# A change to a kernel

A Trainium2 kernel in raw Bass. Each change is traced through the code before it is run; then its result is given, and at the end why.

## The inputs

From the reference program:

~~~python
kernel_name = 'mk_prb_d2_jaxref_r4_c920f0'
~~~

The reference program's inputs, by name, type and shape:

~~~text
L0_attn_x: float32 [8, 512, 256]
L0_attn_W_in: float32 [1024, 256]
L0_attn_conv_w: float32 [512, 1, 4]
L0_attn_conv_b: float32 [512]
L0_attn_W_xproj: float32 [48, 512]
L0_attn_W_dt: float32 [512, 16]
L0_attn_b_dt: float32 [512]
L0_attn_A_log: float32 [512, 16]
L0_attn_D_param: float32 [512]
L0_attn_W_out: float32 [256, 512]
L0_ffn_w_gate: float32 [704, 256]
L0_ffn_w_up: float32 [704, 256]
L0_ffn_w_down: float32 [256, 704]
L1_attn_w_qkv: float32 [768, 256]
L1_attn_b_qkv: float32 [768]
L1_attn_w_out: float32 [256, 256]
L1_attn_b_out: float32 [256]
L1_ffn_wqkv: float32 [2, 256, 1536]
L1_ffn_q_scale: float32 [2, 64]
L1_ffn_k_scale: float32 [2, 64]
L1_ffn_wo: float32 [2, 512, 256]
L1_ffn_ln_g: float32 [2, 256]
L1_ffn_ln_b: float32 [2, 256]
L1_ffn_w1: float32 [2, 256, 1364]
L1_ffn_b1: float32 [2, 1364]
L1_ffn_w2: float32 [2, 682, 256]
L1_ffn_b2: float32 [2, 256]
~~~

## The kernel

This version passes the check below. Parts that the changes do not touch are left out, as marked.

~~~python
from contextlib import ExitStack
import numpy as np
import concourse.bass as bass
from concourse import mybir
ALU = mybir.AluOpType
ACT = mybir.ActivationFunctionType
F32 = mybir.dt.float32
BF16 = mybir.dt.bfloat16
U32 = mybir.dt.uint32
AX = mybir.AxisListType
P = 128
EXPONENT = 0x7F800000
# ... lines 13 to 17 left out
    def at(self, it, k):
        assert 0 <= k <= self.per, (k, self.per)
        return it * self.per + k + 1
# ... lines 21 to 25 left out
        self.sem, self.s, self.eng, self.it, self.k = sem, sem.s, eng, 0, 0
    def turn(self, it):
        self.it, self.k = it, 0
    def at(self, k):
        return self.sem.at(self.it, k)
# ... lines 31 to 40 left out
def fp4_steps(dve, st, src, out, blk, work, p, n):
    g = n // 16
    amax, scale, inv = blk[0:p, 0, 0:g], blk[0:p, 1, 0:g], blk[0:p, 2, 0:g]
# ... lines 44 to 62 left out
def fp4_part(dve, st, rows, blk, work, p, n, part):
    g = n // 16
    amax, scale, inv = blk[0:p, 0, 0:g], blk[0:p, 1, 0:g], blk[0:p, 2, 0:g]
# ... lines 66 to 80 left out
def mamba_and_fp4_ffn(nc, io, W, x1_dram, bc_dram, NB):
    T, D, DI, NS, R, I = 512, 256, 512, 16, 16, 704
    TT, DC, IC = T // P, D // P, DI // P
# ... lines 84 to 86 left out
    GROUPS = NS // NG
# ... lines 88 to 92 left out
    XQ, TURN_XQ, TAKE_XQ = [11, 15, 18], 29, 30
# ... lines 94 to 115 left out
    with ExitStack() as ctx:
# ... lines 117 to 126 left out
        cols = sb("cols", [P, 3, IC])
# ... lines 128 to 162 left out
        ps_t = ctx.enter_context(nc.psum_tensor("ps_t", [P, 512], F32))
        ps_o = ps_t[:, :].rearrange("p (t d) -> p t d", t=2)
# ... lines 165 to 180 left out
        w_turned = ctx.enter_context(nc.semaphore("a_w_turned"))
        w_copied = ctx.enter_context(nc.semaphore("a_w_copied"))
        w_steps = S("a_w_steps", 3 * (FP4_STEPS + 1), "dve")
        s_zero = ctx.enter_context(nc.semaphore("a_zeroed"))
        s_aneg = ctx.enter_context(nc.semaphore("a_negA"))
# ... lines 186 to 234 left out
        stored = W["a_stored"]
        sems["sp"].append(stored)
# ... lines 237 to 254 left out
        def _(sp):
# ... lines 256 to 300 left out
            def tail(b):
                sp.wait_ge(x1_ready.s, x1_ready.at(b, 2))
                sp.dma_start(x1_dram[b].rearrange("(t p) d -> p t d", p=P), xr[:, :, :]).then_inc(stored.s, 16)
# ... lines 304 to 308 left out
            def body(b, prev, more, more2):
                for s in range(-2, SCANS):
# ... lines 311 to 328 left out
                    if s == STORE + 2:
                        sp.wait_ge(stored.s, stored.at(b, 0))
# ... lines 331 to 344 left out
        def _(pool):
# ... lines 346 to 357 left out
            def prepare(n, s):
                if s == NORM[0]:
                    pool.wait_ge(x_steps.s, x_steps.at(n, 2 * TT + 1))
                    pool.wait_ge(xn_ready.s, xn_ready.at(n, 0))
                    pool.tensor_tensor(veps[:, :], mv[:, :, 1], eps[:, :], ALU.add).then_inc(g_steps.s, 1)
# ... lines 363 to 366 left out
                for t in range(TT):
                    if s == NORM[t] and (not isinstance(n, int) or n not in (0, NB)):
                        pool.tensor_scalar(xn[:, t, :], xn[:, t, :], mv[:, t, 0:1], rstd[:, t:t + 1],
                                           ALU.subtract, ALU.mult).then_inc(xn_ready.s, 1)
# ... lines 371 to 383 left out
            def add_delta(m, c):
                pool.wait_ge(soft.s, soft_at(m, "ln", c))
                pool.tensor_tensor(delta[:, c, :], delta[:, c, :], xin[:, c, 3:], ALU.add).then_inc(delta_ready.s, 1)
            def weigh_u(b, c):
                pool.tensor_tensor(du[:, c % 2, :], delta[:, c, :], u[:, c, :], ALU.mult).then_inc(du_ready.s, 1)
# ... lines 389 to 442 left out
        def _(dve):
# ... lines 444 to 456 left out
            def negative():
                dve.wait_ge(s_aneg, 1 + 5 * IC)
                dve.tensor_scalar(a_neg[:, :, :], a_neg[:, :, :], -1.0, None, ALU.mult).then_inc(s_aneg, 1)
            def normalise(n):
                dve.wait_ge(g_steps.s, g_steps.at(n, 2))
                for t in range(TT):
                    dve.tensor_scalar(xn[:, t, :], xn[:, t, :], mv[:, t, 0:1], rstd[:, t:t + 1],
                                      ALU.subtract, ALU.mult).then_inc(xn_ready.s, 1)
# ... lines 465 to 470 left out
            def prepare(n, s):
# ... lines 472 to 481 left out
                if s in XQ:
                    part = XQ.index(s)
# ... lines 484 to 491 left out
            def gate_y(b, c):
# ... lines 493 to 498 left out
                dve.tensor_tensor(y[:, c, :], ps_y[:, :], z[:, c, :], ALU.mult).then_inc(y_ready.s, 1)
            def ffn(b, s, prev, more):
                for t in range(TT):
                    begin = (HIDDEN if more else HIDDEN_L)[t]
                    if begin <= s < begin + 3:
                        rows, blk = h[:, HB[t], :], blk_h[:, HB[t], :, :]
                        if s == begin:
# ... lines 506 to 513 left out
                            dve.tensor_tensor(rows.rearrange("p (a n) -> p a n", a=2), ps_p[:, :, 0:HALF],
                                              sg[:, :].rearrange("p (a n) -> p a n", a=2), ALU.mult).then_inc(h_ready.s, 1)
                            dve.wait_ge(h_ready.s, h_ready.at(b, t + 1))
                        part = s - begin
# ... lines 518 to 537 left out
            def body(b, prev, more):
                flat = lambda ap: ap.rearrange("p n t -> p (n t)")
                for s in range(SCANS):
# ... lines 541 to 555 left out
                    dve.tensor_tensor(tile, h_all, bcC[:, s % ROWS, :, :], ALU.mult).then_inc(weighed.s, 1)
            batches(dve, first, body, tail)
        @block.scalar
        def _(act):
# ... lines 560 to 577 left out
            def softplus(m, c):
# ... lines 579 to 583 left out
                act.activation(xin[:, c, 3:], ps_t[:, :], ACT.Abs, bias=cols[:, 1, c:c + 1]).then_inc(soft.s, 1)
                act.activation(delta[:, c, :], ps_t[:, :], ACT.Relu, bias=cols[:, 1, c:c + 1]).then_inc(soft.s, 1)
# ... lines 586 to 604 left out
            def prepare(n, s):
# ... lines 606 to 623 left out
                for c in range(IC):
                    if s == U[c]:
# ... lines 626 to 634 left out
                        act.activation(to, ps_p[:, c % 2, :], ACT.Silu, bias=cols[:, 0, c:c + 1]).then_inc(u_ready.s, 1)
# ... lines 636 to 668 left out
            def take_x1(b, i):
                act.wait_ge(x1_sum.s, x1_sum.at(b, i + 1))
                act.activation(xr[:, 2 * i:2 * i + 2, :], ps_o, ACT.Copy).then_inc(x1_ready.s, 1)
# ... lines 672 to 685 left out
            def ffn(b, s, more):
                take_half(b, s, 0, more)
                if s == (TAKE_SUM if more else TAKE_SUM_L):
                    act.wait_ge(ffn_sum.s, ffn_sum.at(b, 1))
                    act.activation(xr[:, 0:2, :], ps_o, ACT.Copy).then_inc(ffn_ready.s, 1)
# ... lines 691 to 699 left out
            def first(n):
# ... lines 701 to 704 left out
                for c in range(IC):
# ... lines 706 to 709 left out
                    act.activation(u[:, c, :], X_BANKS[c], ACT.Silu, bias=cols[:, 0, c:c + 1]).then_inc(u_ready.s, 1)
# ... lines 711 to 718 left out
                for c in range(3):
                    act.wait_ge(dt_proj.s, dt_proj.at(n, c + 1))
                    act.activation(xin[:, c, 3:], DT_BANKS[c], ACT.Abs, bias=cols[:, 1, c:c + 1]).then_inc(soft.s, 1)
                    act.activation(delta[:, c, :], DT_BANKS[c], ACT.Relu, bias=cols[:, 1, c:c + 1]).then_inc(soft.s, 1)
# ... lines 723 to 1044 left out
def sparse_weights(W):
    D, DC = 256, 2
    w, at = W["gate_up"], 0
# ... lines 1048 to 1054 left out
def load_sparse_weights(eng, io, W):
    D = 256
    w_qkv, w_o, v_bias, o_bias, qk_bias, head_mask = sparse_weights(W)
# ... lines 1058 to 1064 left out
def block_sparse_attention(nc, io, W, x1_dram, xn_dram, base_dram, NB):
    T, D, NH, HD = 512, 256, 16, 16
    TT, DC, G = T // P, D // P, 4
    PARTS = [[(0, 0)], [(0, 1), (0, 2)], [(0, 3), (1, 3)], [(1, 0)], [(1, 1), (1, 2)]]
    QUADS, GROUPS, SLOTS = 5, 10, 3
    with ExitStack() as ctx:
# ... lines 1071 to 1075 left out
        w_qkv, w_o, v_bias, o_bias, qk_bias, head_mask = sparse_weights(W)
        xn, res = W["rows"], W["sum"]
        pair_mask = sb("b_pair_mask", [P, 2])
        row_mask = sb("b_row_mask", [P, 2])
        sixteenths = sb("b_sixteenths", [P, 8])
        ones_row = sb("b_ones_row", [P, 2])
        swap = sb("b_swap", [P, G, 2, HD])
# ... lines 1083 to 1086 left out
        xb = sb("b_xb", [P, TT, D])
# ... lines 1088 to 1100 left out
        o_num = sb("b_o_num", [P, T])
        o_den = sb("b_o_den", [P, T])
        num = sb("b_num", [P, T])
        den = sb("b_den", [P, T])
        inv = sb("b_inv", [P, T])
        oT = sb("b_oT", [P, DC, T])
        ps_s = ctx.enter_context(nc.psum_tensor("b_ps_s", [P, 4, 512], F32))
        ps_t = ctx.enter_context(nc.psum_tensor("b_ps_t", [P, 3, 512], F32))
        ps_o = ctx.enter_context(nc.psum_tensor("b_ps_o", [P, 512], F32))
        s_w = W["b_weights"]
        s_const = ctx.enter_context(nc.semaphore("b_const"))
        s_mask = ctx.enter_context(nc.semaphore("b_mask"))
# ... lines 1113 to 1134 left out
        xb_ready = S("b_xb", 1, "pool")
# ... lines 1136 to 1143 left out
        pv_done = S("b_pv", DC * QUADS, "pe")
        first_out = S("b_first_out", DC, "act")
        o_ready = S("b_o_ready", DC, "pool")
        out_parts = S("b_out_parts", DC, "dve")
        inv_ready = S("b_inv_ready", DC, "dve")
        inv_swapped = S("b_inv_swapped", DC, "pe")
        oT_ready = S("b_oT_ready", DC, "dve")
        out_done = S("b_out", 1, "pe")
        res_ready = S("b_res_ready", 1, "dve")
        xn_stored = S("b_xn_stored", 16, "sp")
        stored = W["b_stored"]
        sems["sp"].append(stored)
        x_in = S("b_x_in", 16, "sp")
        xb_in = S("b_xb_in", 16, "sp")
        v_steps = S("b_v_steps", TT, "dve")
        ticks = S("b_ticks", 1, "dve")
        mv_ready = S("b_mv", TT, "dve")
        g_steps = S("b_g_steps", 1, "pool")
        rstd_ready = S("b_rstd", 1, "pool")
        done_ahead = (x_in, v_steps, ticks, mv_ready, g_steps, rstd_ready, xn_ready, v_proj, v_taken)
        CONSTANTS, MASKS = 8, 3
        block = ctx.enter_context(nc.Block())
        def rows(g):
            return slice(32 * g, 32 * g + 32)
        def query_heads(k):
            return (0, 1) if k % 2 == 0 else (2, 3)
        def key_heads(k):
            return (2, 3) if k % 2 == 0 else (0, 1)
        def pair_of(m, k):
            return (1, 1, 0, 1, 0, 1, 0, 1, 0, 1)[k] if m else (1, 1, 1, 0, 1, 0, 1, 1, 0, 1)[k]
# ... lines 1174 to 1186 left out
        def _(sp):
# ... lines 1188 to 1195 left out
            def load_xb(n):
                sp.wait_ge(res_ready.s, res_ready.at(n, 0))
                sp.dma_start(xb[:, :, :], tiles(x1_dram[n])).then_inc(xb_in.s, 16)
            def put_rows(b):
                sp.wait_ge(res_ready.s, res_ready.at(b, 1))
                sp.dma_start(tiles(base_dram[b]), res[:, :, :]).then_inc(stored.s, 16)
# ... lines 1202 to 1227 left out
        def _(pool):
# ... lines 1229 to 1231 left out
            pool.memset(sixteenths[:, :], 0.0).then_inc(s_const, 1)
            pool.memset(swap[:, :, :, :], 0.0).then_inc(s_const, 1)
            pool.wait_ge(s_const, 2)
            pool.affine_select(out=sixteenths[:, :], in_=sixteenths[:, :], compare_op=ALU.not_equal, fill=1.0,
                               base=0, pattern=[[-HD, 8]], channel_multiplier=1).then_inc(s_const, 1)
            for f in range(2):
                pool.affine_select(out=swap[:, :, f, :], in_=swap[:, :, f, :], compare_op=ALU.not_equal, fill=1.0,
                                   base=-HD * (1 - f), pattern=[[-2 * HD, G], [-1, HD]], channel_multiplier=1)\
                    .then_inc(s_const, 1)
            pool.memset(negmax[:, :, :, :], 0.0).then_inc(s_const, 1)
# ... lines 1242 to 1244 left out
            last.then_inc(s_const, 1)
            pool.memset(mhalf[:, :], -0.5)
            pool.memset(eps[:, :], LN_EPS).then_inc(s_const, 1)
            pool.wait_ge(s_const, CONSTANTS)
            pool.wait_ge(s_w, 16 * 6)
            pool.wait_ge(s_mask, MASKS)
            def root(n):
                pool.wait_ge(mv_ready.s, mv_ready.at(n, TT))
                pool.tensor_tensor(veps[:, :], mv[:, :, 1], eps[:, :], ALU.add).then_inc(g_steps.s, 1)
                pool.wait_ge(g_steps.s, g_steps.at(n, 1))
                pool.tensor_tensor(rstd[:, :], veps[:, :], mhalf[:, :], ALU.pow).then_inc(rstd_ready.s, 1)
            def add_bias(n):
                pool.wait_ge(xb_in.s, xb_in.at(n, 16))
                pool.tensor_tensor(xb[:, :, :], xb[:, :, :], bc(o_bias[:, :].unsqueeze(1), [P, TT, D]), ALU.add)\
                    .then_inc(xb_ready.s, 1)
            def mask(n, m, e, uses, b):
# ... lines 1261 to 1264 left out
                pool.tensor_scalar(ka[:, m, e, :], raw[:, 1, :], row_mask[:, e:e + 1], ones_row[:, e:e + 1],
                                   ALU.mult, ALU.add).then_inc(masked.s, 1)
# ... lines 1267 to 1273 left out
            def place_v(n, m):
                pool.wait_ge(v_taken.s, v_taken.at(n, 1))
                pool.wait_ge(pv_done.s, pv_done.at(n, 0) if m else pv_done.at(n, 0) - QUADS)
                add_v_bias(m)
            def part_out(b, m):
                pool.wait_ge(first_out.s, first_out.at(b, m + 1))
                pool.wait_ge(out_parts.s, out_parts.at(b, m))
                pool.tensor_tensor(o_num[:, :], o_raw[:, :], bc(row_mask[:, 0:1], [P, T]), ALU.mult)
                pool.tensor_scalar(o_den[:, :], o_raw[:, :], row_mask[:, 1:2], None, ALU.mult).then_inc(o_ready.s, 1)
# ... lines 1283 to 1310 left out
        def _(dve):
# ... lines 1312 to 1314 left out
            dve.wait_ge(s_const, CONSTANTS)
            dve.tensor_tensor(pair_mask[:, :], head_mask[:, 0:2], head_mask[:, 2:4], ALU.add).then_inc(s_mask, 1)
# ... lines 1317 to 1319 left out
            dve.tensor_scalar(row_mask[:, :], pair_mask[:, :], 4.0, None, ALU.mult).then_inc(s_mask, 1)
# ... lines 1321 to 1331 left out
            def norm(n):
                dve.wait_ge(rstd_ready.s, rstd_ready.at(n, 1))
                dve.wait_ge(xn_stored.s, xn_stored.at(n, 0))
                for t in range(TT):
                    dve.tensor_scalar(xn[:, t, :], x_sb[:, t, :], mv[:, t, 0:1], rstd[:, t:t + 1],
                                      ALU.subtract, ALU.mult).then_inc(xn_ready.s, 1)
# ... lines 1338 to 1354 left out
            def add_maxima(n, m):
                dve.wait_ge(max_turned.s, max_turned.at(n, m + 1))
                dve.wait_ge(masked.s, masked.at(n, 2 * m + 2))
                for e in range(2):
                    dve.scalar_tensor_tensor(qa[:, m, e, :], ps_s[:, 0, :], ones_row[:, e:e + 1], qa[:, m, e, :],
                                             ALU.mult, ALU.add).then_inc(qa_ready.s, 1)
            def take_second_out(b, m):
                dve.wait_ge(pv_done.s, pv_done.at(b, m * QUADS + QUADS))
                dve.wait_ge(o_ready.s, o_ready.at(b, m + 1))
                dve.wait_ge(oT_ready.s, oT_ready.at(b, m))
                dve.scalar_tensor_tensor(num[:, :], ps_o[:, :], row_mask[:, 1:2], o_num[:, :], ALU.mult, ALU.add)
                dve.scalar_tensor_tensor(den[:, :], ps_o[:, :], row_mask[:, 0:1], o_den[:, :], ALU.mult, ALU.add)\
                    .then_inc(out_parts.s, 1)
            def invert(b, m, part):
                cols = slice(part * P, (part + 1) * P)
                if part == 0:
                    dve.wait_ge(out_parts.s, out_parts.at(b, m + 1))
                    dve.wait_ge(inv_swapped.s, inv_swapped.at(b, m))
                last = dve.reciprocal(inv[:, cols], den[:, cols])
                if part == 3:
                    last.then_inc(inv_ready.s, 1)
            def divide(b, m):
                dve.wait_ge(inv_swapped.s, inv_swapped.at(b, m + 1))
                dve.wait_ge(out_done.s, out_done.at(b, 0))
                dve.tensor_tensor(oT[:, m, :], num[:, :], ps_s[:, 0, :], ALU.mult).then_inc(oT_ready.s, 1)
            def take_v(n):
                dve.wait_ge(v_proj.s, v_proj.at(n, 1))
                dve.wait_ge(v_ready.s, v_ready.at(n, 0))
                dve.tensor_copy(v_rows[:, :, :], ps_s[:, 0:2, :].rearrange("p a (t d) -> p (a t) d", t=2)).then_inc(v_taken.s, 1)
            def add_rows(b):
                dve.wait_ge(xb_ready.s, xb_ready.at(b, 1))
                dve.wait_ge(stored.s, stored.at(b, 0))
                dve.wait_ge(out_done.s, out_done.at(b, 1))
                dve.tensor_tensor(res[:, :, :], ps_s[:, 0:2, :].rearrange("p a (t d) -> p (a t) d", t=2), xb[:, :, :], ALU.add)\
                    .then_inc(res_ready.s, 1)
# ... lines 1390 to 1408 left out
            def body(b, prev, more, more2):
                n = b + 1
                for k in range(GROUPS):
                    half(b, 0, k, more)
                    if prev:
                        if k == 0:
                            take_second_out(b - 1, 1)
                        if 2 <= k <= 5:
                            invert(b - 1, 1, k - 2)
                        if k == 7:
                            divide(b - 1, 1)
                    if k == 8:
                        add_maxima(b, 1)
                    if prev and k == 9:
                        add_rows(b - 1)
                for k in range(GROUPS):
                    half(b, 1, k, more)
                    if k == 0:
                        take_second_out(b, 0)
                    if 1 <= k <= 4:
                        invert(b, 0, k - 1)
                    if k == 7:
                        divide(b, 0)
                    if more and k == 5:
                        take_v(n)
                    if more2 and k == 6:
                        statistics(n + 1)
                    if more and k == 8:
                        add_maxima(n, 0)
# ... lines 1438 to 1448 stand in the diff
            seed(act, sems["act"], done_ahead)
            def take_x(n, h, b, use):
                k, half = h // 2, slice(256 * (h % 2), 256 * (h % 2) + 256)
                act.wait_ge(filled.s, used(b, use))
                act.activation(xT[:, k, half], bank(use)[:, 0:256], ACT.Copy).then_inc(emptied.s, 1)
# ... lines 1454 to 1467 left out
            def pt_free(b, m, i, prev):
                if i == 0 and (m or prev):
                    act.wait_ge(pv_done.s, pv_done.at(b, m * QUADS) - 1)
                if i == 1:
                    act.wait_ge(pv_done.s, pv_done.at(b, m * QUADS))
                if i == 3:
                    act.wait_ge(pv_done.s, pv_done.at(b, m * QUADS + 1))
                if i == 4:
                    act.wait_ge(pv_done.s, pv_done.at(b, m * QUADS + 2))
            def take_first_out(b, m):
                act.wait_ge(pv_done.s, pv_done.at(b, m * QUADS + 3))
                act.wait_ge(o_ready.s, o_ready.at(b, m))
                act.activation(o_raw[:, :], ps_o[:, :], ACT.Copy).then_inc(first_out.s, 1)
# ... lines 1481 to 1507 left out
        def _(pe):
# ... lines 1509 to 1521 left out
            def project_qk(n, m, keys, b, use, x_use):
                if keys == 0:
                    pe.wait_ge(emptied.s, used(b, x_use))
                free(b, use)
                at = (DC * keys + m) * P
                for k in range(DC):
                    last = pe.matmul(bank(use), w_qkv[:, k, at:at + P], xT[:, k, :], start=(k == 0), stop=(k == DC - 1))
                last.then_inc(filled.s, 1)
            def project_v(n, ts):
                for t in ts:
                    for k in range(DC):
                        last = pe.matmul(ps_s[:, t // 2, t % 2 * D:t % 2 * D + D], xT[:, k, t * P:(t + 1) * P],
                                         w_qkv[:, k, 2 * D:3 * D], start=(k == 0), stop=(k == DC - 1))
                if ts[-1] == TT - 1:
                    last.then_inc(v_proj.s, 1)
# ... lines 1537 to 1571 left out
            def turn_maxima(n, m):
                pe.wait_ge(max_ready.s, max_ready.at(n, m * GROUPS + GROUPS))
                for t in range(TT):
                    last = pe.transpose(ps_s[:, 0, t * P:(t + 1) * P], negmax[:, m, t, :], ident[:, :])
                last.then_inc(max_turned.s, 1)
            def weigh(b, m, i, uses, b_used):
                pe.wait_ge(emptied.s, used(b_used, uses["p", m, 2 * i + 1, 1]))
                if i == 0:
                    pe.wait_ge(v_ready.s, v_ready.at(b, m + 1))
                    pe.wait_ge(out_parts.s, out_parts.at(b, m))
# ... lines 1582 to 1586 left out
                for n, (q, c) in enumerate(work):
                    e, blk = PARTS[q][c]
                    w = T // len(PARTS[q])
                    for g in range(G):
                        last = pe.matmul(attended(ps_o[rows(g), :], blk), v[:, blk, 8 * m + 2 * g + e, :],
                                         shaped(pt[:, q % SLOTS, g, c * w:(c + 1) * w], blk),
                                         start=(i in (0, 3) and n == 0), stop=(i in (2, 4) and n == len(work) - 1),
                                         skip_group_check=True)
                last.then_inc(pv_done.s, 1)
            def swap_inverse(b, m):
                pe.wait_ge(inv_ready.s, inv_ready.at(b, m + 1))
                pe.matmul(ps_s[:, 0, :], swap[:, :, :, :].rearrange("p g f d -> p (g f d)"), inv[:, :], start=True, stop=True)\
                    .then_inc(inv_swapped.s, 1)
            def project_out(b):
                pe.wait_ge(oT_ready.s, oT_ready.at(b, DC))
                for t in range(TT):
                    for k in range(DC):
                        last = pe.matmul(ps_s[:, t // 2, t % 2 * D:t % 2 * D + D], oT[:, k, t * P:(t + 1) * P], w_o[:, k, :],
                                         start=(k == 0), stop=(k == DC - 1))
                last.then_inc(out_done.s, 1)
            def first():
# ... lines 1608 to 1614 stand in the diff
                    if k >= 2:
                        pe.wait_ge(max_ready.s, max_ready.at(0, k - 1))
                    score(0, 0, k, k % 2)
                    if k in (1, 3):
# ... lines 1619 to 1624 stand in the diff
                pe.wait_ge(max_ready.s, max_ready.at(0, GROUPS + 1))
                score(0, 1, 1, 1)
            def body(b, prev, more, more2):
                n = b + 1
                uses = USES if more else LAST
                for k in range(GROUPS):
# ... lines 1631 to 1643 left out
                    if k == 8:
                        if prev:
                            pe.wait_ge(oT_ready.s, oT_ready.at(b, 0))
# ... lines 1647 to 1649 left out
                    if more:
                        for h in turned_at(0, k):
                            turn_x(n, h, b, uses["x", h])
                        for keys in projected_at(0, k):
                            project_qk(n, 0, keys, b, uses["qk", 0, keys], uses["x", 3])
                    if prev and k == 7:
                        pe.wait_ge(max_ready.s, max_ready.at(b, 2 * GROUPS - 1))
                        swap_inverse(b - 1, 1)
                    if prev and k == 9:
                        pe.wait_ge(qa_ready.s, qa_ready.at(b, 4))
                        project_out(b - 1)
                for k in range(GROUPS):
                    if more:
                        if k == 1:
                            if prev:
                                pe.wait_ge(res_ready.s, res_ready.at(b, 0))
# ... lines 1666 to 1688 left out
                    if more and k == 8:
                        pe.wait_ge(oT_ready.s, oT_ready.at(b, 1))
# ... lines 1691 to 1693 left out
                    if more and k == 4:
                        pe.wait_ge(max_ready.s, max_ready.at(n, 6))
                        project_v(n, (0, 1))
                    if more and k == 5:
                        project_v(n, (2, 3))
                    if more:
                        for keys in projected_at(1, k):
                            project_qk(n, 1, keys, b, uses["qk", 1, keys], uses["x", 3])
                    if k == 7:
# ... lines 1703 to 1711 stand in the diff
    FULL = (JC - 1) * P
    for name, shape in (("c_w_qkv", [P, 2, 3 * INNER]), ("c_w_o", [P, INNER // P, D]), ("c_w_1", [P, 2, 2 * FULL + P]),
                        ("c_w_2", [P, JC, D]), ("c_ln_cols", [P, L, 2, 2]), ("c_b1_cols", [P, L, 2, JC]),
                        ("c_b2_row", [P, L, D]), ("c_b1_tail", [P, L, 2, JC]), ("c_qk_scale", [P, L, 2, HD]),
                        ("c_rot_c0", [P, 4, 2, HD]), ("c_rot_s0", [P, 4, 2, HD]), ("c_mask32", [P, 2 * P]),
                        ("c_x", [P, 4, D])):
        W[name] = ctx.enter_context(nc.sbuf_tensor(name, shape, F32))
    for name in ("c_clear", "c_qkv_in", "c_rest_in", "c_tables"):
        W[name] = ctx.enter_context(nc.semaphore(name))
# ... lines 1721 to 1755 left out
def local_attention_layers(nc, io, W, stream, base_dram, out, NB):
    L, T, D, NH, HD, HID = 2, 512, 256, 8, 64, 682
    TT, DC, IC = T // P, D // P, NH * HD // P
    INNER = NH * HD
    JC = 6
    UNIT = [(qt, [g + p, g + p + 2]) for g, rows in ((0, (0, 1, 2, 3)), (4, (1, 2, 3, 0))) for qt in rows for p in range(2)]
    UNITS = len(UNIT)
    PAIRS = UNITS // 2
    HALF = PAIRS // 2
    AHEAD, TURN_LAG, PV_LAG = 3, 2, 3
    with ExitStack() as ctx:
# ... lines 1767 to 1772 left out
        w_qkv, w_o, w_1, w_2 = W["c_w_qkv"], W["c_w_o"], W["c_w_1"], W["c_w_2"]
# ... lines 1774 to 1790 left out
        q_cos = sb("c_q_cos", [P, 2, 2, INNER])
        q_sin = sb("c_q_sin", [P, 2, 2, INNER])
# ... lines 1793 to 1799 left out
        den = sb("c_den", [P, UNITS, 2])
        inv = sb("c_inv", [P, UNITS, 2])
        tiny = sb("c_tiny", [P, 2, NH])
        down = sb("c_down", [P, P])
        oT = sb("c_oT", [P, IC, T])
# ... lines 1805 to 1814 left out
        ps_s = ctx.enter_context(nc.psum_tensor("c_ps_s", [P, 4, 512], F32))
        ps_t = ctx.enter_context(nc.psum_tensor("c_ps_t", [P, 2, 512], F32))
        ps_o = ctx.enter_context(nc.psum_tensor("c_ps_o", [P, 2, 512], F32))
# ... lines 1818 to 1820 left out
        s_c = ctx.enter_context(nc.semaphore("c_const"))
        rot_ready = ctx.enter_context(nc.semaphore("c_rot_ready"))
# ... lines 1823 to 1833 left out
        raw_ready = S("c_raw", TT, "dve")
        raw_sum = S("c_raw_sum", TT, "pool")
# ... lines 1836 to 1846 left out
        pv_done = S("c_pv", PAIRS, "pe")
        inv_ready = S("c_inv_ready", UNITS, "dve")
        pr_ready = S("c_pr_ready", UNITS, "pool")
        oT_ready = S("c_oT_ready", IC - 1, "act")
# ... lines 1851 to 1868 left out
        stored = S("c_stored", 16, "sp")
# ... lines 1870 to 1893 left out
        def _(sp):
# ... lines 1895 to 1899 left out
            def body(l, b, it, nl, nb):
# ... lines 1901 to 1905 left out
                if nl is not None:
                    sp.wait_ge(x_turned.s, x_turned.at(it, DC))
                    if nl != l:
                        sp.wait_ge(stored.s, stored.at(it - NB + 1, 16))
                    sp.dma_start(x_sb[:, :, :], tiles(stream[nl, nb])).then_inc(x_in.s, 16)
                if l < L - 1:
                    sp.wait_ge(xo_ready.s, xo_ready.at(it, 2))
                    sp.dma_start(fours(stream[l + 1, b]), xo[:, :, :]).then_inc(stored.s, 16)
# ... lines 1914 to 1919 left out
            sp.wait_ge(stored.s, stored.at(L * NB, 0))
        @block.gpsimd
        def _(pool):
# ... lines 1923 to 1933 left out
            def turn_heads(n, t):
                pool.wait_ge(raw_ready.s, raw_ready.at(n, t + 1))
                pool.tensor_tensor(q_cos[:, t % 2, :, :], q_cos[:, t % 2, :, :], q_sin[:, t % 2, :, :], ALU.add)\
                    .then_inc(raw_sum.s, 1)
# ... lines 1938 to 1942 left out
            def scale_heads(n, t):
                pool.wait_ge(rn_ready.s, rn_ready.at(n, t + 1))
                pool.wait_ge(raw_sum.s, raw_sum.at(n, t + 1))
                pool.wait_ge(k_turned.s, k_turned.at(n, 0))
                pool.tensor_tensor(qr[:, t, :, :].rearrange("p a (h d) -> p (a h) d", d=HD),
                                   q_cos[:, t % 2, :, :].rearrange("p a (h d) -> p (a h) d", d=HD),
                                   bc(rn[:, :, :].rearrange("p a h -> p (a h)").unsqueeze(2), [P, 2 * NH, HD]), ALU.mult)\
                    .then_inc(qr_ready.s, 1)
            def scale_rows(it, u):
                w = P * nk(u)
                rows = pr[:, u % 6, 0:2 * w].rearrange("p (h n) -> p h n", h=2)
                pool.wait_ge(inv_ready.s, inv_ready.at(it, u + 1))
                pool.tensor_tensor(rows, rows, bc(inv[:, u, :].unsqueeze(2), [P, 2, w]), ALU.mult)\
                    .then_inc(pr_ready.s, 1)
            def residual(l, it):
# ... lines 1958 to 1960 left out
                ins = pool.tensor_tensor(xa2[:, :, :], xa[:, :, :], bc(b2_row[:, l, :].unsqueeze(1), [P, TT, D]), ALU.add)
                ins.then_inc(g_steps.s, 1)
                pool.wait_ge(g_steps.s, g_steps.at(it, 2))
                if l == L - 1:
                    pool.wait_ge(base_in.s, base_in.at(it - (L - 1) * NB, 16))
                    pool.tensor_tensor(xa2[:, :, :], xa2[:, :, :], xo[:, :, :], ALU.add).then_inc(xa2_ready.s, 1)
                else:
                    pool.sem_inc(xa2_ready.s, 1)
            def root(it):
                pool.wait_ge(mv_ready.s, mv_ready.at(it, TT))
                pool.tensor_tensor(veps[:, :], mv[:, :, 1], eps[:, :], ALU.add).then_inc(g_steps.s, 1)
                pool.wait_ge(g_steps.s, g_steps.at(it, 1))
# ... lines 1973 to 1979 stand in the diff
                n, more = it + 1, nl is not None
                for u in range(UNITS):
                    scale_rows(it, u)
                if more:
                    turn_heads(n, 0)
                    inverse_norms(n, 0)
                    scale_heads(n, 0)
                    turn_heads(n, 1)
                    inverse_norms(n, 1)
                root(it)
                if more:
                    scale_heads(n, 1)
                    turn_heads(n, 2)
# ... lines 1993 to 1995 left out
                if more:
                    turn_heads(n, 3)
# ... lines 1998 to 2001 left out
        def _(dve):
# ... lines 2003 to 2009 left out
            for l in range(L):
                every = lambda ap: bc(ap.unsqueeze(1), [P, TT, 2, ap.shape[2]])
                dve.tensor_tensor(rot_c[:, l, :, :, :], rot_c0[:, :, :, :], every(qk_scale[:, l, :, :]), ALU.mult)\
                    .then_inc(rot_ready, 1)
                dve.tensor_tensor(rot_s[:, l, :, :, 0:H2], rot_s0[:, :, :, 0:H2], every(qk_scale[:, l, :, H2:HD]), ALU.mult)\
                    .then_inc(rot_ready, 1)
                dve.tensor_tensor(rot_s[:, l, :, :, H2:HD], rot_s0[:, :, :, H2:HD], every(qk_scale[:, l, :, 0:H2]), ALU.mult)\
                    .then_inc(rot_ready, 1)
            def rotate(l, n, t):
# ... lines 2019 to 2025 left out
                for a in range(2):
                    raw = halves(ps_s[:, pair(t) + a, :])
                    dve.tensor_tensor(halves(q_cos[:, t % 2, a, :]), raw,
                                      bc(rot_c[:, l, t, a, :].unsqueeze(1), [P, NH, HD]), ALU.mult)
                    for i in range(2):
                        to, of = slice(i * H2, i * H2 + H2), slice(H2 - i * H2, HD - i * H2)
# ... lines 2032 to 2037 stand in the diff
                dve.tensor_reduce(ss[:, :, :], sq[:, t % 2, :, :].rearrange("p a (h d) -> p a h d", h=NH), AX.X, ALU.add)\
                    .then_inc(ss_raw.s, 1)
                dve.wait_ge(ss_raw.s, ss_raw.at(n, t + 1))
                dve.tensor_tensor(ssc[:, :, :], ss[:, :, :], tiny[:, :, :], ALU.max).then_inc(ss_ready.s, 1)
            def take_k(n, t):
                dve.wait_ge(k_turned.s, k_turned.at(n, t + 1))
                dve.tensor_copy(kT[:, :, t * P:(t + 1) * P], ps_t[:, 1, :].rearrange("p (c n) -> p c n", c=IC))\
                    .then_inc(kT_ready.s, 1)
            def masked_maximum(it, u):
# ... lines 2047 to 2049 left out
                for i in range(2):
                    cols = slice(i * w, (i + 1) * w)
                    last = dve.tensor_tensor_reduce(ps_s[:, u % 4, cols], ps_s[:, u % 4, cols],
                                                    mask32[:, 2 * P - w:2 * P], -1.0, 3.0e38, ALU.add, ALU.min,
                                                    negmax[:, u, i:i + 1])
                last.then_inc(max_ready.s, 1)
            def inverse(it, u):
                dve.wait_ge(exp_ready.s, exp_ready.at(it, u + 1))
                dve.reciprocal(inv[:, u, :], den[:, u, :]).then_inc(inv_ready.s, 1)
            def take_p(it, u):
                w = 2 * P * nk(u)
                dve.wait_ge(p_turned.s, p_turned.at(it, u + 1))
                if u >= 8:
                    dve.wait_ge(pv_done.s, pv_done.at(it, u // 2 - 3))
# ... lines 2064 to 2073 stand in the diff
                    if u < 4:
                        inverse(it, u)
            def body(l, b, it, nl, nb):
                n, more = it + 1, nl is not None
                take_p(it, 0)
                for s in range(AHEAD, PAIRS + TURN_LAG):
                    if s <= PAIRS:
                        inverse(it, 2 * s - 2)
                    if s == HALF + PV_LAG:
                        dve.wait_ge(pv_done.s, pv_done.at(it, HALF))
                        dve.wait_ge(wo_done.s, wo_done.at(it, 0))
                        dve.tensor_copy(fours(oT[:, 1, :]), ps_o[:, 1, :].rearrange("q (p t) -> q p t", t=TT)).then_inc(oT_second.s, 1)
# ... lines 2086 to 2092 left out
                if more:
                    for t in range(2):
                        rotate(nl, n, t)
                        squares(n, t)
# ... lines 2097 to 2100 left out
                for half in (slice(P, D), slice(0, P)):
                    dve.tensor_tensor(xa[:, :, half], ps_x[:, :, half], xr[:, :, half], ALU.add).then_inc(xa_ready.s, 1)
# ... lines 2103 to 2115 left out
                for t in range(TT):
                    for half, src in enumerate((xa[:, t, 0:P], xa[:, t - 1, P:D] if t else xsh)):
                        dve.tensor_scalar(hn[:, t, half * P:(half + 1) * P], src, mv[:, t, 0:1], rstd[:, t:t + 1],
                                          ALU.subtract, ALU.mult).then_inc(hn_ready.s, 1)
# ... lines 2120 to 2124 left out
                for j in range(JC):
                    m = jj(j)
                    dve.wait_ge(gl_ready.s, gl_ready.at(it, j + 1))
                    dve.scalar_tensor_tensor(hid[0:m, j, :], ag(j, 0)[0:m, :], b1_cols[0:m, l, 0, j:j + 1],
                                             gl[0:m, j % 2, :], ALU.add, ALU.mult).then_inc(hid_ready.s, 1)
# ... lines 2130 to 2137 left out
                dve.wait_ge(stored.s, stored.at(it, 0))
                for half in range(2):
# ... lines 2140 to 2144 left out
                    ts = slice(2 * half, 2 * half + 2)
                    dve.wait_ge(y_done.s, y_done.at(it, half + 1))
                    dve.tensor_tensor(xo[:, ts, :], ps_y[:, ts, :], xa2[:, ts, :], ALU.add).then_inc(xo_ready.s, 1)
# ... lines 2148 to 2150 left out
        def _(act):
# ... lines 2152 to 2154 left out
            def take_x(n):
                for k in range(DC):
                    act.wait_ge(x_turned.s, x_turned.at(n, k + 1))
                    act.activation(xT[:, k, k:k + T], ps_s[:, k, :], ACT.Copy).then_inc(xT_ready.s, 1)
            def square(n, t):
                act.wait_ge(q_proj.s, q_proj.at(n, t + 1))
                act.wait_ge(ss_raw.s, ss_raw.at(n, max(t - 1, 0)))
                for a in range(2):
                    last = act.activation(sq[:, t % 2, a, :], ps_s[:, pair(t) + a, :], ACT.Square)
                last.then_inc(sq_ready.s, 1)
            def take_v(n, t):
                act.wait_ge(v_proj.s, v_proj.at(n, t + 1))
                act.activation(v[:, t, :, 0:HD], halves(ps_o[:, t % 2, :]), ACT.Copy).then_inc(v_ready.s, 1)
            def take_o(it, g):
                act.wait_ge(pv_done.s, pv_done.at(it, (g + 1) * HALF))
                if g == 0:
                    act.wait_ge(wo_done.s, wo_done.at(it, 0))
                for i in range(2 if g else 1):
                    act.activation(fours(oT[:, 2 * g + i, :]), ps_o[:, i, :].rearrange("q (p t) -> q p t", t=TT), ACT.Copy).then_inc(oT_ready.s, 1)
            def exponents(it, u):
# ... lines 2175 to 2178 left out
                for i in range(2):
                    last = act.activation(pr[:, u % 6, i * w:(i + 1) * w], ps_s[:, u % 4, i * w:(i + 1) * w],
                                          ACT.Exp, scale=-1.0, bias=negmax[:, u, i:i + 1], accum_out=den[:, u, i:i + 1])
                last.then_inc(exp_ready.s, 1)
            def take_second_p(it, s):
# ... lines 2184 to 2186 left out
                if s >= 4:
                    act.wait_ge(pv_done.s, pv_done.at(it, s - 3))
                act.activation(pt[:, u % 8, 0:w], ps_t[:, 1, 0:w], ACT.Copy).then_inc(pt_second.s, 1)
            def take_q(n, t):
                act.wait_ge(q_turned.s, q_turned.at(n, t + 1))
                act.activation(qT[:, :, t * P:(t + 1) * P], ps_t[:, 0, :].rearrange("p (c n) -> p c n", c=IC), ACT.Copy)\
                    .then_inc(qT_ready.s, 1)
            def first(it):
                take_x(it)
# ... lines 2196 to 2203 stand in the diff
            def body(l, b, it, nl, nb):
                n, more = it + 1, nl is not None
                take_second_p(it, 0)
                for s in range(AHEAD, PAIRS):
                    exponents(it, 2 * s)
                    take_second_p(it, s - TURN_LAG)
# ... lines 2210 to 2221 left out
                if l == L - 1:
                    act.wait_ge(stored.s, stored.at(it, 0))
# ... lines 2224 to 2252 left out
                if l == L - 1:
                    act.wait_ge(xo_ready.s, xo_ready.at(it, 2))
                    act.dma_start(out[b].rearrange("(p t) d -> p t d", p=P), xo[:, :, :]).then_inc(stored.s, 16)
            layers(act, first, body)
        @block.tensor
        def _(pe):
# ... lines 2259 to 2264 left out
            def turn_x(n):
                for k in range(DC):
                    turn(ps_s[:, k, :], x_sb, k).then_inc(x_turned.s, 1)
            def project_qk(n, t):
                if t >= 2:
                    pe.wait_ge(raw_ready.s, raw_ready.at(n, t - 1))
                for a in range(2):
                    for k in range(DC):
                        last = pe.matmul(ps_s[:, pair(t) + a, :], xT[:, k, t * P:(t + 1) * P],
                                         w_qkv[:, k, a * INNER:(a + 1) * INNER], start=(k == 0), stop=(k == DC - 1))
                last.then_inc(q_proj.s, 1)
            def project_v(n, t):
                if t >= 2:
                    pe.wait_ge(v_ready.s, v_ready.at(n, t - 1))
                for k in range(DC):
                    last = pe.matmul(ps_o[:, t % 2, :], xT[:, k, t * P:(t + 1) * P], w_qkv[:, k, 2 * INNER:3 * INNER],
                                     start=(k == 0), stop=(k == DC - 1))
                last.then_inc(v_proj.s, 1)
            def turn_qk(n, t):
                pe.wait_ge(qr_ready.s, qr_ready.at(n, t + 1))
                if t:
                    pe.wait_ge(qT_ready.s, qT_ready.at(n, t))
                    pe.wait_ge(kT_ready.s, kT_ready.at(n, t))
                for a in range(2):
                    for c in range(IC):
                        last = pe.transpose(ps_t[:, a, c * P:(c + 1) * P], qr[:, t, a, c * P:(c + 1) * P],
                                            W["ident"][:, :])
                    last.then_inc((k_turned if a else q_turned).s, 1)
# ... lines 2293 to 2317 left out
            def weigh(it, s):
# ... lines 2319 to 2324 left out
                if s == HALF:
                    pe.wait_ge(oT_ready.s, oT_ready.at(it, 1))
                    pe.wait_ge(oT_second.s, oT_second.at(it, 1))
                for i in range(2):
                    for k in range(nk(us[0])):
                        for u in us:
# ... lines 2331 to 2333 left out
                            last = pe.matmul(ps_o[64 * p:64 * p + 64, i, qt * P:(qt + 1) * P],
                                             v[:, qt - nk(u) + 1 + k, h, :], pt[:, u % 8, at:at + P],
                                             start=(s % HALF == 0 and k == 0), stop=(s % HALF == HALF - 1 and k == nk(u) - 1),
                                             skip_group_check=True)
                last.then_inc(pv_done.s, 1)
            def down_rows(it, ts):
                for t in ts:
                    for j in range(JC):
                        if t == 0 and j >= JC - 2:
                            pe.wait_ge(hid_ready.s, hid_ready.at(it, j + 1))
                        last = pe.matmul(ps_y[:, t, :], hid[:, j, t * P:(t + 1) * P], w_2[:, j, :],
                                         start=(j == 0), stop=(j == JC - 1))
                if t % 2:
                    last.then_inc(y_done.s, 1)
            def first(it):
# ... lines 2349 to 2360 stand in the diff
                    score(it, s)
            def body(l, b, it, nl, nb):
                n, more = it + 1, nl is not None
                turn_p(it, 0)
                for s in range(AHEAD, PAIRS + PV_LAG):
                    if s < PAIRS:
# ... lines 2367 to 2373 left out
                    if s == PAIRS + PV_LAG - 1 and more:
# ... lines 2375 to 2377 left out
                        project_qk(n, 0)
                    if s >= PV_LAG:
                        weigh(it, s - PV_LAG)
                if more:
                    project_qk(n, 1)
                pe.wait_ge(oT_ready.s, oT_ready.at(it, IC - 1))
                pe.wait_ge(rest_in, 16 * 7 * (l + 1))
                for t in range(TT):
                    for c in range(IC):
                        last = pe.matmul(ps_x[:, t, :], oT[:, c, t * P:(t + 1) * P], w_o[:, c, :],
                                         start=(c == 0), stop=(c == IC - 1))
                last.then_inc(wo_done.s, 1)
                if more:
                    project_v(n, 0)
                    project_v(n, 1)
                pe.wait_ge(xa_ready.s, xa_ready.at(it, 2))
                pe.matmul(xsh, down[:, :], xa[:, TT - 1, P:D], start=True, stop=True).then_inc(shifted.s, 1)
                if more:
                    project_qk(n, 2)
                    project_v(n, 2)
# ... lines 2398 to 2404 left out
                for j in range(JC):
# ... lines 2406 to 2409 left out
                    elif more:
                        pe.wait_ge(raw_ready.s, raw_ready.at(n, TT - 1 + j))
# ... lines 2412 to 2431 left out
def build(nc, io, out, NB):
# ... lines 2433 to 2436 left out
    with ExitStack() as ctx:
# ... lines 2438 to 2440 left out
        W["b_weights"] = ctx.enter_context(nc.semaphore("b_weights"))
# ... lines 2442 to 2473 left out
    half = np.arange(0, d, 2, dtype=f)
# ... lines 2475 to 2502 left out
~~~

## The check

Each version is built for the chip and then run in the instruction-level simulator with its race detector on. The run must end, and the outputs must be finite and agree with the reference within bounds. A version can fail by a data race, a semaphore race, a deadlock, NaN or inf, wrong values, a read of memory that it has not written, or a refusal by the build. The simulator fills memory that was never written with NaN and refuses most reads of bytes that still belong to an earlier tile. The race detector takes semaphore waits and drains, with what follows from them, as order. Queue order serves between TensorE's matmuls and transposes, except in the row-tile case below; on another engine it does not order a compute instruction's write after an earlier compute instruction's read, whatever the distance. It also counts as data races, when nothing orders them, two engines on one PSUM bank and 32-partition quadrant, reads included; two matmuls from different row tiles of one tiling mode into one bank and quadrant; and two Pool instructions in which different Q7 cores both read or both write the same 16 partitions, the cores being counted from each operand's start partition. A wait on an engine's compute instruction covers its earlier compute instructions. Most reads of SBUF or PSUM bytes last written under another tensor's name are refused, padding included.

## Change 1, to the kernel above

~~~diff
--- before.py
+++ after.py
@@ -1438,11 +1438,37 @@
                     if more2 and k == 9:
                         norm(n + 1)
             def last(b):
-                take_second_out(b, 1)
-                for part in range(4):
-                    invert(b, 1, part)
-                divide(b, 1)
-                add_rows(b)
+                cols = lambda t: slice(t * P, (t + 1) * P)
+                dve.wait_ge(pv_done.s, pv_done.at(b, DC * QUADS))
+                dve.wait_ge(o_ready.s, o_ready.at(b, DC))
+                dve.wait_ge(oT_ready.s, oT_ready.at(b, 1))
+                dve.scalar_tensor_tensor(den[:, :], ps_o[:, :], row_mask[:, 0:1], o_den[:, :], ALU.mult, ALU.add)\
+                    .then_inc(out_parts.s, 1)
+                dve.wait_ge(out_parts.s, out_parts.at(b, DC))
+                def invert_part(t):
+                    dve.reciprocal(inv[:, cols(t)], den[:, cols(t)]).then_inc(inv_ready.s, 1)
+                def divide_part(t):
+                    dve.wait_ge(inv_swapped.s, inv_swapped.at(b, 1) + t + 1)
+                    dve.tensor_tensor(oT[:, 1, cols(t)], num[:, cols(t)], ps_s[:, t % 2, cols(t)], ALU.mult).then_inc(oT_ready.s, 1)
+                invert_part(0)
+                dve.scalar_tensor_tensor(num[:, :], ps_o[:, :], row_mask[:, 1:2], o_num[:, :], ALU.mult, ALU.add)\
+                    .then_inc(inv_ready.s, 1)
+                invert_part(1)
+                dve.wait_ge(inv_ready.s, inv_ready.at(b, 1) + 2)
+                divide_part(0)
+                invert_part(2)
+                divide_part(1)
+                invert_part(3)
+                dve.wait_ge(xb_ready.s, xb_ready.at(b, 1))
+                dve.wait_ge(stored.s, stored.at(b, 0))
+                divide_part(2)
+                divide_part(3)
+                for half in range(2):
+                    ts = slice(2 * half, 2 * half + 2)
+                    dve.wait_ge(out_done.s, out_done.at(b, 0) + half + 1)
+                    add = dve.tensor_tensor(res[:, ts, :], ps_s[:, 2 + half, :].rearrange("p (t d) -> p t d", t=2), xb[:, ts, :],
+                                            ALU.add)
+                add.then_inc(res_ready.s, 1)
             batches(dve, first, body, last)
         @block.scalar
         def _(act):
@@ -1608,7 +1634,6 @@
                 for h in range(4):
                     turn_x(0, h, 0, FIRST["x", h])
                 pe.wait_ge(s_w, 16 * 6)
-                pe.wait_ge(s_const, CONSTANTS)
                 for keys in range(2):
                     project_qk(0, 0, keys, 0, FIRST["qk", 0, keys], FIRST["x", 3])
                 for k in range(GROUPS):
@@ -1619,6 +1644,7 @@
                         project_first_v(k // 2)
                     if k in (4, 6):
                         project_qk(0, 1, k // 2 - 2, 0, FIRST["qk", 1, k // 2 - 2], FIRST["x", 3])
+                pe.wait_ge(s_const, CONSTANTS)
                 pe.wait_ge(max_ready.s, max_ready.at(0, GROUPS - 1))
                 turn_maxima(0, 0)
                 score(0, 1, 0, 1)
@@ -1703,9 +1729,24 @@
                         pe.wait_ge(*((max_ready.s, max_ready.at(n, 9)) if more else (res_ready.s, res_ready.at(b, 0))))
                         swap_inverse(b, 0)
             def last(b):
+                def out_part(t, k):
+                    return pe.matmul(ps_s[:, 2 + t // 2, t % 2 * D:t % 2 * D + D], oT[:, k, t * P:(t + 1) * P], w_o[:, k, :],
+                                     start=(k == 0), stop=(k == DC - 1), skip_group_check=True)
+                pe.wait_ge(oT_ready.s, oT_ready.at(b, 1))
+                for t in range(TT):
+                    out_part(t, 0)
                 weigh(b, 1, 4, LAST, b)
-                swap_inverse(b, 1)
-                project_out(b)
+                for t in range(TT):
+                    pe.wait_ge(inv_ready.s, inv_ready.at(b, 1) + t + 1 + (t > 0))
+                    pe.matmul(ps_s[:, t % 2, t * P:(t + 1) * P], swap[:, :, :, :].rearrange("p g f d -> p (g f d)"),
+                              inv[:, t * P:(t + 1) * P], start=True, stop=True).then_inc(inv_swapped.s, 1)
+                    if t:
+                        pe.wait_ge(oT_ready.s, oT_ready.at(b, 1) + t)
+                        last = out_part(t - 1, 1)
+                        if t == 2:
+                            last.then_inc(out_done.s, 1)
+                pe.wait_ge(oT_ready.s, oT_ready.at(b, 1) + TT)
+                out_part(TT - 1, 1).then_inc(out_done.s, 1)
             batches(pe, first, body, last)
 def local_attention_weights(nc, ctx, W):
     D, JC, HID, INNER, HD, L = 256, 6, 682, 512, 64, 2
@@ -1973,7 +2014,6 @@
                 pool.tensor_tensor(rstd[:, :], veps[:, :], mhalf[:, 0:TT], ALU.pow).then_inc(rstd_ready.s, 1)
             def first(it):
                 for t in range(TT):
-                    turn_heads(it, t)
                     inverse_norms(it, t)
                     scale_heads(it, t)
             def body(l, b, it, nl, nb):
@@ -2032,6 +2072,10 @@
                         last = dve.tensor_tensor(halves(q_sin[:, t % 2, a, :])[:, :, to], raw[:, :, of],
                                                  bc(rot_s[:, l, t, a, to].unsqueeze(1), [P, NH, H2]), ALU.mult)
                 last.then_inc(raw_ready.s, 1)
+            def sum_heads(n, t):
+                dve.wait_ge(raw_ready.s, raw_ready.at(n, t + 1))
+                dve.tensor_tensor(q_cos[:, t % 2, :, :], q_cos[:, t % 2, :, :], q_sin[:, t % 2, :, :], ALU.add)\
+                    .then_inc(raw_sum.s, 1)
             def squares(n, t):
                 dve.wait_ge(sq_ready.s, sq_ready.at(n, t + 1))
                 dve.wait_ge(rn_ready.s, rn_ready.at(n, t))
@@ -2064,10 +2108,12 @@
                 dve.tensor_copy(pt[:, u % 8, 0:w], ps_t[:, u % 2, 0:w]).then_inc(pt_ready.s, 1)
             def first(it):
                 for t in range(TT):
+                    squares(it, t)
                     rotate(0, it, t)
-                    squares(it, t)
-                    if t:
-                        take_k(it, t - 1)
+                    sum_heads(it, t)
+                    if t >= 2:
+                        take_k(it, t - 2)
+                take_k(it, TT - 2)
                 take_k(it, TT - 1)
                 for u in range(2 * AHEAD):
                     masked_maximum(it, u)
@@ -2196,8 +2242,9 @@
                 for t in range(TT):
                     square(it, t)
                     take_v(it, t)
-                    if t:
-                        take_q(it, t - 1)
+                    if t >= 2:
+                        take_q(it, t - 2)
+                take_q(it, TT - 2)
                 take_q(it, TT - 1)
                 for u in range(2 * AHEAD):
                     exponents(it, u)
@@ -2349,12 +2396,14 @@
                 pe.wait_ge(qkv_in, 32)
                 turn_x(it)
                 pe.wait_ge(xT_ready.s, xT_ready.at(it, DC))
-                for t in range(TT + 1):
-                    if t < TT:
-                        project_qk(it, t)
-                        project_v(it, t)
-                    if t:
-                        turn_qk(it, t - 1)
+                for t in range(TT - 1):
+                    project_qk(it, t)
+                    project_v(it, t)
+                turn_qk(it, 0)
+                project_qk(it, TT - 1)
+                project_v(it, TT - 1)
+                for t in range(1, TT):
+                    turn_qk(it, t)
                 pe.wait_ge(qT_ready.s, qT_ready.at(it, TT))
                 pe.wait_ge(kT_ready.s, kT_ready.at(it, TT))
                 for s in range(AHEAD):
~~~

### Trace

1. The hunks, in order.
 - DVE `last` in the sparse block: den now comes before num, there are four `invert_part` and four `divide_part`, and two half adds into `res`. It touches `ps_o`, `ps_s` banks 0 to 3, and `out_parts`, `inv_ready`, `oT_ready`.
 - PE `first`: the `s_const` wait moves later, to just before `turn_maxima`.
 - PE `last`: `out_part(t, 0)` for four t comes before the final `weigh`, then swaps per quarter in banks 0 and 1, with `out_part(t, 1)` between them into banks 2 and 3.
 - Local layers, Pool `first`: `turn_heads` goes.
 - DVE: `sum_heads` is new, and `first` is reordered.
 - ACT `first`: `take_q` runs two tiles behind.
 - PE `first`: `turn_qk(0)` comes after three projections.

2. Do the DVE counts in `last` agree with PE's? `at(it, k)` is `it * per + k + 1`. Let B be `inv_ready.at(b, 1)`. The increments are part 0 to B+1, num to B+2, part 1 to B+3, part 2 to B+4, part 3 to B+5. PE waits for `B + t + 1 + (t > 0)`, which is B+1, B+3, B+4, B+5. Each covers its own quarter of `inv`. DVE waits for B+2 before `divide_part(0)`, so `num` has landed. The `den` write is covered by `out_parts.at(b, DC)` before the first reciprocal. Five increments exceed `per` = 2, but no later batch in this block uses the semaphore.

3. Could a swap overwrite a bank under a DVE read? Swap 0 writes bank 0 columns 0:128, swap 1 bank 1 columns 128:256, swap 2 bank 0, swap 3 bank 1. Before swap 2, PE has passed `oT_ready.at(b, 1) + 1` in trip t=1, which is the end of divide 0. Before swap 3 it has passed +2. Divide 0 in bank 0 can overlap only swap 1 in bank 1. `divide_part(t)` waits for `inv_swapped.at(b, 1) + t + 1`, exactly swap t. These close.

4. Could the half adds meet PE writes? `out_done` rises after `out_part(1, 1)` (trip t=2), then after `out_part(3, 1)`. Half 0 reads bank 2 after the first rise, while PE goes on in bank 3. Half 1 reads bank 3 after the second. The indices are right: t=0,1 in bank 2 and t=2,3 in bank 3. `xb` and `stored` are waited for. `oT[:, 0]` was ready by `oT_ready.at(b, 1)`, and `oT[:, 1]` quarter t by the count +t+1. The dropped `out_done.at(b, 0)` wait was passed by `add_rows(b - 1)` when there was an earlier batch. The dropped `inv_swapped.at(b, 1)` wait was passed in `divide(b, 0)`.

5. Are banks 2 and 3 free when `out_part(t, 0)` starts? The maxima scores run a half ahead, and without `more` no next-batch scores follow in the second half. The definition of `bank(use)` is left out, so an overlap of those banks with probability tiles cannot be settled.

6. Do the accumulation groups in banks 2 and 3 survive? The line is `start=(k == 0), stop=(k == DC - 1), skip_group_check=True`. The issue order is:
 - `out_part(0, 0)`: start, bank 2, columns 0:256, bits set there.
 - `out_part(1, 0)`: start, bank 2, columns 256:512.
 - `out_part(2, 0)`: start, bank 3, columns 0:256.
 - `out_part(3, 0)`: start, bank 3, columns 256:512.
 The Trainium skill's PSUM page states that a matmul with the first flag clears the written bits over the whole 2 KiB bank in each quadrant that it writes, not just its own columns. All 128 partitions are written, so `out_part(1, 0)` clears the bits of columns 0:256 in bank 2. The data stays and the bits are clear.

7. What does the second pass do? `out_part(0, 1)` has start=False and targets bank 2 columns 0:256. The bits are clear, so it overwrites instead of adding: the k=0 product of tile 0 is lost. `out_part(1, 1)` targets 256:512, whose bits its own start set last, so it adds correctly. In bank 3, `out_part(2, 1)` overwrites, because `out_part(3, 0)` cleared its bits, and `out_part(3, 1)` adds. Can a write in between restore the bits? The final `weigh` writes `ps_o`, another tensor, and the swaps write banks 0 and 1. Nothing does. The old `project_out` ran k inside t, so each group ended before the next start in its bank. `skip_group_check=True` turns off the group check that might have refused the interleaving.

8. How large is the effect? Row tiles 0 and 2 of the last batch get only the `oT[:, 1]` half of the output projection. That half-missing sum goes into `res`, then to `base_dram`, and on to the output. The numbers stay finite; half the attention term is missing for 256 of 512 rows.

9. Does the moved `s_const` wait expose a constant? PE reads `swap` only much later. The identity used by `turn_x` has its own setup, unseen here. The masked keys come from Pool, after its own `CONSTANTS` and `MASKS` waits. Other operands of `score` are left out.

10. Do the local layers hang or race?
 - DVE per tile: squares, rotate, sum. `squares(t)` needs `rn_ready.at(n, t)`, which Pool gives after `ss_ready` of t-1, already produced.
 - PE: `project_qk(2)` needs rotate 0, then `turn_qk(0)` needs Pool's scale 0, which needs the sum of tile 0. `project_qk(3)` needs rotate 1, reached before any `take_k`.
 - DVE in trip 2 does `take_k(0)` after `turn_qk(0)`; in trip 3 `take_k(1)` needs `turn_qk(1)`, which needs `qT_ready` and `kT_ready` of tile 0, from trip 2 of ACT and DVE. No cycle shows.
 - `rotate` frees a projection bank that ACT's square also read, and the preceding `squares` waited for `sq_ready`. This closes.

11. Is `raw_sum` met by two engines' increments? DVE raises it by four in `first`, and Pool's `scale_heads` waits for each. Pool's own increments for the next iteration come after those waits, so the increments are ordered.

12. Weighing: the order of waits holds in the printed lines. The certain fault is the lost k=0 product in row tiles 0 and 2, on every schedule, since PE issue order fixes it. An overlap with hidden bank use is only possible. The forecast is finite wrong values in the last batch.

Verdict before the run: it gives wrong values (chance of passing: 4 in 100).

### Result

The version passed the check.

## Why change 1 passed

A near version failed with a data race:

~~~text
PsumBankConflict: PSUM bank conflict (core 0): PE WRITE(b_ps_s) and the earlier DVE READ(b_ps_s) both use PSUM bank 0, partitions 0-31, and nothing orders them: the earlier instruction is DVE instruction #1406 and engine PE is only synchronized with DVE instructions through #1405.
Prior Instruction I-5819 : DVE TensorTensor wait:S[b_last_swapped]>=1 out=[dt.float32@b_oT_set+512:[[1024, 128], [1, 128]]] in=[dt.float32@b_num_set:[[512, 128], [1, 128]], dt.float32@b_ps_s_set:[[2048, 128], [1, 128]]] op=AluOpType.mult  update:S[b_last_oT]++1
[cut]
~~~

From that version to this one (the hunks that bear on the fault; 2 others are left out):

~~~diff
--- before.py
+++ after.py
@@ -1451,13 +1447,13 @@
                 dve.wait_ge(out_parts.s, out_parts.at(b, DC))
                 def invert_part(t):
-                    dve.reciprocal(inv[:, cols(t)], den[:, cols(t)]).then_inc(s_last_inv, 1)
+                    dve.reciprocal(inv[:, cols(t)], den[:, cols(t)]).then_inc(inv_ready.s, 1)
                 def divide_part(t):
-                    dve.wait_ge(s_last_swapped, t + 1)
-                    dve.tensor_tensor(oT[:, 1, cols(t)], num[:, cols(t)], ps_s[:, 0, cols(t)], ALU.mult).then_inc(s_last_oT, 1)
+                    dve.wait_ge(inv_swapped.s, inv_swapped.at(b, 1) + t + 1)
+                    dve.tensor_tensor(oT[:, 1, cols(t)], num[:, cols(t)], ps_s[:, t % 2, cols(t)], ALU.mult).then_inc(oT_ready.s, 1)
                 invert_part(0)
                 dve.scalar_tensor_tensor(num[:, :], ps_o[:, :], row_mask[:, 1:2], o_num[:, :], ALU.mult, ALU.add)\
-                    .then_inc(s_last_inv, 1)
+                    .then_inc(inv_ready.s, 1)
                 invert_part(1)
-                dve.wait_ge(s_last_inv, 2)
+                dve.wait_ge(inv_ready.s, inv_ready.at(b, 1) + 2)
                 divide_part(0)
                 invert_part(2)
@@ -1742,14 +1738,14 @@
                 weigh(b, 1, 4, LAST, b)
                 for t in range(TT):
-                    pe.wait_ge(s_last_inv, t + 1 + (t > 0))
-                    pe.matmul(ps_s[:, 0, t * P:(t + 1) * P], swap[:, :, :, :].rearrange("p g f d -> p (g f d)"),
-                              inv[:, t * P:(t + 1) * P], start=True, stop=True).then_inc(s_last_swapped, 1)
+                    pe.wait_ge(inv_ready.s, inv_ready.at(b, 1) + t + 1 + (t > 0))
+                    pe.matmul(ps_s[:, t % 2, t * P:(t + 1) * P], swap[:, :, :, :].rearrange("p g f d -> p (g f d)"),
+                              inv[:, t * P:(t + 1) * P], start=True, stop=True).then_inc(inv_swapped.s, 1)
                     if t:
-                        pe.wait_ge(s_last_oT, t)
+                        pe.wait_ge(oT_ready.s, oT_ready.at(b, 1) + t)
                         last = out_part(t - 1, 1)
                         if t == 2:
-                            last.then_inc(s_last_out, 1)
-                pe.wait_ge(s_last_oT, TT)
-                out_part(TT - 1, 1).then_inc(s_last_out, 1)
+                            last.then_inc(out_done.s, 1)
+                pe.wait_ge(oT_ready.s, oT_ready.at(b, 1) + TT)
+                out_part(TT - 1, 1).then_inc(out_done.s, 1)
             batches(pe, first, body, last)
 def local_attention_weights(nc, ctx, W):
~~~

The easiest break is the pipelined swap and divide in `last`: PE writes swap t+1 while DVE may still be reading swap t. This version writes `ps_s[:, t % 2, t * P:(t + 1) * P]` and reads `ps_s[:, t % 2, cols(t)]`, so neighbouring trips use different banks. Reuse two trips later is covered by `pe.wait_ge(oT_ready.s, oT_ready.at(b, 1) + t)`, which PE passes in trip t before swap t+1: swap 2 follows divide 0, swap 3 follows divide 1.

The near version kept every quarter in `ps_s[:, 0, ...]`. Its message names the read of divide 0: output `b_oT_set+512`, wait `b_last_swapped` >= 1. PE was synchronized only through #1405, likely `invert_part(1)`, since swap 1 waits for a count of 3; the divide is #1406. Disjoint columns do not help, because the check states that two engines on one bank and quadrant conflict. The semaphore renaming did not decide this.

One risk is not settled. By the Trainium skill's PSUM page, the start of `out_part(1, 0)` clears the written bits of `out_part(0, 0)` in bank 2, and `out_part(0, 1)` then overwrites. The pass does not show that loss; whether the simulator clears less or the bounds absorb it is unknown. A chip run: not run.

The trace in hindsight. Step 12 and the verdict failed as a forecast. Steps 6 to 8 took `start=(k == 0)` with two column halves per bank and applied the skill page's whole-bank clear, which is what the page states for the chip; step 12 then treated that as a near-certain failure of the check. Two things went unchecked: that the simulator clears as widely as the page says, and that half an attention term in 256 rows of one batch exceeds the bounds, for which no magnitude was formed. The stated check gives neither number, so the printed code supported a suspicion about the chip, not near-certainty about this check. The pass does not refute the page.

Step 3 closed the near version's fault correctly, and the counts of step 2 stand. Step 5 left open what `pe.wait_ge(oT_ready.s, oT_ready.at(b, 1))` covers: DVE's instructions up to `divide(b, 0)`. Step 10 skipped the reuse of `q_cos[:, t % 2, ...]`: `squares` now precedes `rotate`, and its wait on `rn_ready.at(n, t)` covers Pool's earlier `scale_heads` of tile t-2.

To carry over. When a PSUM result is split into column pieces passed between PE and DVE, check that the next piece's write uses another bank or waits for the previous read. Treat interleaved start flags in one bank as a chip risk by the PSUM page, and keep that apart from what the simulator's bounds will reject.
